# A change to a kernel

A Trainium2 kernel in raw Bass. Each change is traced through the code before it is run; then its result is given, and at the end why.

## The inputs

The reference program's inputs, by name, type and shape:

~~~text
x: float32 [32, 64, 128]
ctx_1024: float32 [32, 1601, 128]
mask_BxS2_ik0: int32 [32, 1601]
mask_1x1xSxS2_bk1: bool [1, 1, 64, 1601]
mask_BxSxS2_bk1: bool [32, 64, 1601]
L0_xattn_Wq: float32 [128, 128]
L0_xattn_bq: float32 [128]
L0_xattn_Wk: float32 [128, 128]
L0_xattn_bk: float32 [128]
L0_xattn_Wv: float32 [128, 128]
L0_xattn_bv: float32 [128]
L0_attn_W_to: float32 [64, 128]
L0_attn_log_decay: float32 [32]
L0_attn_frequencies: float32 [32]
L0_attn_W_from: float32 [128, 64]
L0_attn_ln1_g: float32 [128]
L0_attn_ln1_b: float32 [128]
L0_attn_ln3_g: float32 [128]
L0_attn_ln3_b: float32 [128]
L0_attn_W_ffn1: float32 [512, 128]
L0_attn_b_ffn1: float32 [512]
L0_attn_W_ffn2: float32 [128, 512]
L0_attn_b_ffn2: float32 [128]
L0_ffn_Wg: float32 [128, 16]
L0_ffn_w1: float32 [16, 128, 512]
L0_ffn_w2: float32 [16, 512, 128]
L1_xattn_Wq: float32 [128, 128]
L1_attn_W_attn: float32 [128, 256]
L1_attn_b_attn: float32 [256]
L1_attn_W_k2: float32 [128, 128]
L1_attn_b_k2: float32 [128]
L1_attn_W_proj: float32 [128, 128]
L1_attn_b_proj: float32 [128]
L1_ffn_uzman_embeddings: float32 [8, 128]
L1_ffn_W1: float32 [8, 128, 512]
L1_ffn_b1: float32 [8, 512]
L1_ffn_W2: float32 [8, 512, 128]
L1_ffn_b2: float32 [8, 128]
L1_ffn_onbellek_durumu: float32 [8]
L2_xattn_W_q: float32 [128, 128]
L2_xattn_W_k: float32 [128, 128]
L2_xattn_W_v: float32 [128, 128]
L2_xattn_W_o: float32 [128, 128]
L2_attn_W_in: float32 [512, 128]
L2_attn_conv_w: float32 [256, 1, 4]
L2_attn_conv_b: float32 [256]
L2_attn_W_x: float32 [96, 256]
L2_attn_W_dt: float32 [256, 64]
L2_attn_b_dt: float32 [256]
L2_attn_log_A: float32 [256, 16]
L2_attn_D_param: float32 [256]
L2_attn_W_out: float32 [128, 256]
L2_attn_ln_w: float32 [128]
L2_attn_ln_b: float32 [128]
L2_ffn_W_base: float32 [128, 128]
L2_ffn_b_base: float32 [128]
L2_ffn_Wd1: float32 [8, 128, 32]
L2_ffn_bd1: float32 [8, 32]
L2_ffn_Wd2: float32 [8, 32, 128]
L2_ffn_bd2: float32 [8, 128]
L2_ffn_Wa_down: float32 [8, 128, 64]
L2_ffn_ba_down: float32 [8, 64]
L2_ffn_Wa_up: float32 [8, 64, 128]
L2_ffn_ba_up: float32 [8, 128]
L3_xattn_Wq: float32 [128, 128]
L3_xattn_bq: float32 [128]
L3_xattn_Wk: float32 [128, 128]
L3_xattn_bk: float32 [128]
L3_xattn_Wv: float32 [128, 128]
L3_xattn_bv: float32 [128]
L3_attn_w_qkv: float32 [384, 128]
L3_attn_w_out: float32 [128, 128]
L3_ffn_w_gate: float32 [352, 128]
L3_ffn_w_up: float32 [352, 128]
L3_ffn_w_down: float32 [128, 352]
~~~

## The kernel

This version passes the check below. Parts that the changes do not touch are left out, as marked.

~~~python
from contextlib import ExitStack
import numpy as np
import concourse.bass as bass
from concourse import mybir
F32 = mybir.dt.float32
BF16 = mybir.dt.bfloat16
I32 = mybir.dt.int32
U32 = mybir.dt.uint32
U8 = mybir.dt.uint8
ALU = mybir.AluOpType
ACT = mybir.ActivationFunctionType
AX = mybir.AxisListType
P = 128
B, S, D = 32, 64, 128
# ... lines 15 to 36 left out
    def before(self, name, t, rounds=1):
# ... lines 38 to 81 left out
        self.core, self.nc, self.name, self.ctx = core, core.nc, name, ExitStack()
# ... lines 83 to 571 left out
        self.which = s.sb("which", [P, 8, P])
# ... lines 573 to 767 left out
                nc.vector.tensor_tensor(xs, pb[:, :].rearrange("p (i d) -> p i d", i=4), xs, ALU.add).then_inc(V.did("x"), 1)
        @block.scalar
        def _(act):
            ln_scalar(c, act, V, A, PE, tp)
            for g in range(0, G):
                act.wait_ge(*V.at("ln_T2"))
                act.wait_ge(*V.before("x", g))
                nc.scalar.copy(xg[:, :], c.xnT[:, bass.ds(512 * g, 512)]).then_inc(A.did("xg"), 1)
                act.wait_ge(*PE.at("v", g))
                nc.scalar.copy(v[:, :, :], pa[:, :].rearrange("p (i d) -> p i d", i=4)).then_inc(A.did("v"), 1)
                for i, tag in tiles:
                    if i:
                        heads_turned(c, act, h.sets[(i - 1) % 2], A, PE, tags[i - 1], g)
                    heads_exp(c, act, h.sets[i % 2], V, A, tag, g)
                heads_turned(c, act, h.sets[1], A, PE, tags[3], g)
def two_step_attention(c, name):
    G = NT // 4
    first_at = [i if i < 2 else 2 * i - 2 for i in range(NT)]
    jobs = []
    for i in range(NT + 3):
        jobs += [("second", i - 3)] * (i >= 3) + [("first", i)] * (i < NT)
    J = len(jobs)
    where = {job: p for p, job in enumerate(jobs)}
    GROUP = ("k", "q", "swapped", "shifted", "k2")
    def in_slot(p):
        units = [("back", p - 3)] if 0 <= p - 3 < J else []
        if 0 <= p - 4 < J:
            kind, i = jobs[p - 4]
            units += [("swap", i)] if kind == "first" else [("sumT", i)]
        if 0 <= p - 5 < J and jobs[p - 5][0] == "second":
            units += [("out", jobs[p - 5][1])]
        for g in range(1, G):
            m = p - (8 * g - 8)
            if 0 <= m < len(GROUP):
                units += [(GROUP[m], g)]
        return units
    SLOTS = J + 6
    units = [(n, 0) for n in GROUP] + sum([in_slot(p) for p in range(SLOTS)], [])
    ready = lambda i: i // 4
    with Stage(c, name) as s:
        nc, a = c.nc, c.a
        h = HeadRows(s, jobs, units)
        w, wp = s.sb("w", [P, 3, D]), s.sb("wp", [P, D])
        bias = s.sb("bias", [P, 3])
        bp = s.sb("bp", [P, D])
        causal, strict, gate = s.sb("causal", [P, S]), s.sb("strict", [P, S]), s.sb("gate", [P, 1])
        causal_b, strict_b, ident_b = s.sb("causal_b", [P, 8, S], BF16), s.sb("strict_b", [P, 8, S], BF16), s.sb("ident_b", [P, P], BF16)
        swap, shift = s.sb("swap", [P, P]), s.sb("shift", [P, P])
        qT, kT, k2T = (s.sb(n, [P, G, 512]) for n in ("qT", "kT", "k2T"))
        v, v_swapped = s.sb("v", [P, NT, H, DH + 1]), s.sb("v_swapped", [P, NT, H, DH + 1])
        v_shifted = s.sb("v_shifted", [P, NT, D])
        e, e_swapped = ([s.sb(f"{n}{u}", [P, H, DH + 1]) for u in range(4)] for n in ("e", "e_swapped"))
        y, y2, total, totalT = ([s.sb(f"{n}{u}", [P, D]) for u in range(m)] for n, m in (("y", 4), ("y2_", 2), ("total", 2), ("totalT", 2)))
        loaded, prepared, filled = s.sem("loaded"), s.sem("prepared"), s.sem("filled")
        v_made, e_made, y2_made, total_made = s.sem("v_made"), s.sem("e_made"), s.sem("y2_made"), s.sem("total_made")
        V = Steps(s.sem("vector_steps"), (1, LN_V))
        A = Steps(s.sem("scalar_steps"), (1, LN_A))
        PE = Steps(s.sem("tensor_steps"), (1, LN_P))
        tp = [h.turn[:, 0, :], h.turn[:, 1, :]]
        block = s.block()
        eights = lambda m: m.rearrange("p (h d) -> p h d", d=DH)
        @block.sync
        def _(sp):
            sp.dma_start(h.eight[:, :], a["c_eight_heads"]).then_inc(loaded, 16)
            sp.dma_start(w[:, :, :], a[f"{name}_w"].rearrange("n p d -> p n d")).then_inc(loaded, 16)
            sp.dma_start(bias[:, :], a[f"{name}_bias"]).then_inc(loaded, 16)
            sp.dma_start(wp[:, :], a[f"{name}_W_proj"]).then_inc(loaded, 16)
            sp.dma_start(bp[:, :], a[f"{name}_b_proj"].broadcast_to([P, D])).then_inc(loaded, 16)
            sp.dma_start(causal[:, :], a["c_causal"]).then_inc(loaded, 16)
            sp.dma_start(strict[:, :], a["c_strict"]).then_inc(loaded, 16)
            sp.dma_start(gate[:, :], a["c_gate"]).then_inc(loaded, 16)
            sp.dma_start(swap[:, :], a["c_swap"]).then_inc(loaded, 16)
            sp.dma_start(shift[:, :], a["c_shift"]).then_inc(loaded, 16)
        @block.gpsimd
        def _(pool):
            nc.gpsimd.memset(v[:, :, :, :], 1.0).then_inc(filled, 1)
            nc.gpsimd.memset(v_swapped[:, :, :, :], 1.0).then_inc(filled, 1)
            for u in range(4):
                nc.gpsimd.memset(e[u][:, :, :], 1.0).then_inc(filled, 1)
                nc.gpsimd.memset(e_swapped[u][:, :, :], 1.0).then_inc(filled, 1)
            pool.wait_ge(loaded, 160)
            nc.gpsimd.tensor_scalar(bp[:, :], bp[:, :], 2.0, None, ALU.mult).then_inc(filled, 1)
            pool.wait_ge(filled, 11)
            def values(g):
                pool.wait_ge(*V.at("ln_xn" if g >= 2 else "ln_xn0"))
                nc.gpsimd.tensor_copy(v[:, 4 * g:4 * g + 4, :, 0:DH], c.xn[:, 4 * g:4 * g + 4, :].rearrange("p i (h d) -> p i h d", d=DH))\
                    .then_inc(v_made, 1)
            values(0)
            for p, (kind, i) in enumerate(jobs):
                of = "k" if kind == "first" else "k2"
                pool.wait_ge(*h.read((of, ready(i))))
                rows_spread(c, pool, h, p, (kT if kind == "first" else k2T)[:, i // 4, P * (i % 4):P * (i % 4) + P])
                if p in (1, 7, 13):
                    values((p + 5) // 6)
        @block.tensor
        def _(pe):
            ln_tensor(c, pe, V, A, PE, tp)
            pe.wait_ge(loaded, 160)
            pe.wait_ge(*V.at("ln_T2"))
            pe.wait_ge(*A.at("ln_T3"))
            def of_group(kind, g):
                unit = (kind, g)
                pe.wait_ge(*h.free(unit))
                if kind in ("q", "k", "k2"):
                    weights, right = w[:, ("q", "k", "k2").index(kind), :], c.xnT[:, 512 * g:512 * g + 512]
                else:
                    weights = (swap if kind == "swapped" else shift)[:, :]
                    right = c.xn[:, 4 * g:4 * g + 4, :].rearrange("p i d -> p (i d)")
                nc.tensor.matmul(h.bank(unit), weights, right, start=True, stop=True).then_inc(h.misc_done, 1)
            def late(unit):
                kind, i = unit
                pe.wait_ge(*h.free(unit))
                to = h.bank(unit)[:, 0:P]
                if kind == "swap":
                    pe.wait_ge(e_made, i + 1)
                    nc.tensor.matmul(to.rearrange("p (h d) -> p h d", d=DH), swap[:, :], e[i % 4][:, :, 0:DH], start=True, stop=True)\
                        .then_inc(h.misc_done, 1)
                elif kind == "sumT":
                    pe.wait_ge(total_made, i + 1)
                    nc.tensor.transpose(to, total[i % 2][:, :], c.ident[:, :]).then_inc(h.misc_done, 1)
                else:
                    pe.wait_ge(*h.read(("sumT", i)))
                    nc.tensor.matmul(to, totalT[i % 2][:, :], wp[:, :], start=True, stop=True).then_inc(h.misc_done, 1)
            for kind in GROUP:
                of_group(kind, 0)
            pe.wait_ge(prepared, 1)
            for p in range(SLOTS):
                if p < J:
                    kind, i = jobs[p]
                    pe.wait_ge(*h.read(("q", ready(i))))
                    rows_scores(c, pe, h, p, qT[:, i // 4, P * (i % 4):P * (i % 4) + P], ident_b,
                                 (causal_b if kind == "first" else strict_b)[:, :, :].rearrange("p h k -> p (h k)"))
                if 0 <= p - 1 < J:
                    rows_turn(c, pe, h, p - 1)
                if 0 <= p - 2 < J:
                    kind, i = jobs[p - 2]
                    if kind == "first":
                        pe.wait_ge(v_made, i // 4 + 1)
                        pe.wait_ge(*h.read(("swapped", i // 4)))
                        rows_values(c, pe, h, p - 2, v[:, i, :, :], v_swapped[:, i, :, :])
                    else:
                        pe.wait_ge(*h.read(("swap", i)))
                        rows_values(c, pe, h, p - 2, e[i % 4], e_swapped[i % 4])
                for unit in in_slot(p):
                    if unit[0] == "back":
                        rows_back(c, pe, h, unit[1])
                    elif unit[0] in GROUP:
                        of_group(*unit)
                    else:
                        late(unit)
        @block.vector
        def _(dve):
            ln_vector(c, dve, V, A, PE, tp)
            dve.wait_ge(loaded, 160)
            dve.wait_ge(filled, 11)
            nc.vector.tensor_copy(causal_b[:, :, :], causal[:, :].unsqueeze(1).broadcast_to([P, 8, S]))
            nc.vector.tensor_copy(strict_b[:, :, :], strict[:, :].unsqueeze(1).broadcast_to([P, 8, S]))
            nc.vector.tensor_copy(ident_b[:, :], c.ident[:, :])
            nc.vector.memset(h.pv[:, :, 0:256], 0.0)
            nc.vector.tensor_tensor(c.x[:, :, :], c.x[:, :, :], bp[:, :].unsqueeze(1).broadcast_to([P, NT, D]), ALU.add)\
                .then_inc(prepared, 1)
            dve.wait_ge(prepared, 1)
            def of_group(kind, g):
                unit = (kind, g)
                dve.wait_ge(*h.done(unit))
                if kind == "q":
                    nc.vector.tensor_scalar(qT[:, g, :], h.bank(unit), bias[:, 0:1], DH ** -0.5, ALU.add, ALU.mult).then_inc(*h.reads(unit))
                else:
                    nc.vector.tensor_scalar(k2T[:, g, :], h.bank(unit), bias[:, 2:3], None, ALU.add).then_inc(*h.reads(unit))
            of_group("q", 0)
            of_group("k2", 0)
            for p in range(SLOTS + 1):
                if p < J:
                    rows_less(c, dve, h, p)
                for unit in in_slot(p - 1):
                    kind, i = unit
                    if kind == "out":
                        dve.wait_ge(*h.done(unit))
                        nc.vector.tensor_tensor(c.x[:, i, :], h.bank(unit)[:, 0:P], c.x[:, i, :], ALU.add).then_inc(*h.reads(unit))
                    elif kind in ("q", "k2"):
                        of_group(kind, i)
                if 0 <= p - 3 < J:
                    kind, i = jobs[p - 3]
                    if kind == "first":
                        rows_result(c, dve, h, p - 3, y[i % 4][:, :], None)
                        dve.wait_ge(*h.read(("back", p - 3)))
                        dve.wait_ge(*h.read(("shifted", i // 4)))
                        if i >= 4:
                            dve.wait_ge(h.valued, where["second", i - 4] + 1)
                        nc.vector.tensor_tensor(e[i % 4][:, :, 0:DH], eights(v_shifted[:, i, :]), eights(y[i % 4][:, :]), ALU.subtract)\
                            .then_inc(e_made, 1)
                    else:
                        rows_result(c, dve, h, p - 3, y2[i % 2][:, :], gate[:, 0:1])
                        dve.wait_ge(*h.read(("back", p - 3)))
                        if i >= 2:
                            dve.wait_ge(*h.done(("sumT", i - 2)))
                        nc.vector.tensor_tensor(total[i % 2][:, :], y[i % 4][:, :], y2[i % 2][:, :], ALU.add).then_inc(total_made, 1)
        @block.scalar
        def _(act):
            ln_scalar(c, act, V, A, PE, tp)
            act.wait_ge(loaded, 160)
            act.wait_ge(filled, 11)
            def read(unit):
                kind, i = unit
                if kind not in ("k", "swapped", "shifted", "swap", "sumT"):
                    return
                act.wait_ge(*h.done(unit))
                bank = h.bank(unit)
                if kind == "k":
                    nc.scalar.activation(kT[:, i, :], bank, ACT.Identity, bias=bias[:, 1:2]).then_inc(*h.reads(unit))
                elif kind == "swapped":
                    nc.scalar.copy(v_swapped[:, 4 * i:4 * i + 4, :, 0:DH], bank.rearrange("p (i h d) -> p i h d", i=4, d=DH))\
                        .then_inc(*h.reads(unit))
                elif kind == "shifted":
                    nc.scalar.copy(v_shifted[:, 4 * i:4 * i + 4, :].rearrange("p i d -> p (i d)"), bank).then_inc(*h.reads(unit))
                elif kind == "swap":
                    if i >= 4:
                        act.wait_ge(h.valued, where["second", i - 4] + 1)
                    nc.scalar.copy(e_swapped[i % 4][:, :, 0:DH], eights(bank[:, 0:P])).then_inc(*h.reads(unit))
                else:
                    if i >= 2:
                        act.wait_ge(*h.done(("out", i - 2)))
                    nc.scalar.copy(totalT[i % 2][:, :], bank[:, 0:P]).then_inc(*h.reads(unit))
            for kind in GROUP:
                read((kind, 0))
            for p in range(SLOTS + 1):
                for unit in in_slot(p - 1):
                    read(unit)
                if 0 <= p - 1 < J:
                    rows_copy(c, act, h, p - 1)
                if 0 <= p - 2 < J:
                    rows_take(c, act, h, p - 2)
                if p < J:
                    rows_exp(c, act, h, p)
def spectral_layer(c, name):
    F2 = P
    with Stage(c, name) as s:
        nc, a = c.nc, c.a
        cols = s.sb("cols", [P, 4])
        wto, wfrom = s.sb("wto", [P, F2]), s.sb("wfrom", [F2, D])
        w1, b1 = s.sb("w1", [P, 4 * D]), s.sb("b1", [P, 4])
# ... lines 1009 to 2011 left out
    I = 352
# ... lines 2013 to 2166 left out
def many_head_cross_attention(c, name):
# ... lines 2168 to 2174 left out
    with Stage(c, name) as s:
# ... lines 2176 to 2206 left out
        filled = s.sem("filled")
# ... lines 2208 to 2262 left out
        def _(pool):
            nc.gpsimd.memset(ones_b[:, :], 1.0).then_inc(filled, 1)
            for u in range(3):
                nc.gpsimd.memset(v[u][:, :, :, :], 1.0).then_inc(filled, 1)
            nc.gpsimd.memset(parts[:, :, :, :], 0.0).then_inc(filled, 1)
# ... lines 2268 to 2276 left out
        def _(pe):
# ... lines 2278 to 2285 left out
            pe.wait_ge(filled, 5)
# ... lines 2287 to 2494 left out
        def _(act):
            ln_scalar(c, act, V, A, PE, tp)
            act.wait_ge(filled, 5)
# ... lines 2498 to 2701 left out
def kernel(**inputs):
# ... lines 2703 to 2726 left out
    filled = lambda w: np.concatenate([w, np.zeros((P - w.shape[0],) + w.shape[1:], w.dtype)])
    arrays.update({
        "L0_attn_cols": np.stack([i[f"L0_attn_{n}"] for n in ("ln1_g", "ln1_b", "ln3_g", "ln3_b")], axis=1),
        "L0_attn_W_toT": filled(i["L0_attn_W_to"]).T, "L0_attn_W_fromT": filled(i["L0_attn_W_from"].T),
# ... lines 2731 to 2771 left out
~~~

## The check

Each version is built for the chip and then run in the instruction-level simulator with its race detector on. The run must end, and the outputs must be finite and agree with the reference within bounds. A version can fail by a data race, a semaphore race, a deadlock, NaN or inf, wrong values, a read of memory that it has not written, or a refusal by the build. The simulator fills memory that was never written with NaN and refuses most reads of bytes that still belong to an earlier tile. The race detector takes semaphore waits and drains, with what follows from them, as order. Queue order serves between TensorE's matmuls and transposes, except in the row-tile case below; on another engine it does not order a compute instruction's write after an earlier compute instruction's read, whatever the distance. It also counts as data races, when nothing orders them, two engines on one PSUM bank and 32-partition quadrant, reads included; two matmuls from different row tiles of one tiling mode into one bank and quadrant; and two Pool instructions in which different Q7 cores both read or both write the same 16 partitions, the cores being counted from each operand's start partition. A wait on an engine's compute instruction covers its earlier compute instructions. Most reads of SBUF or PSUM bytes last written under another tensor's name are refused, padding included.

## Change 1, to the kernel above

~~~diff
--- before.py
+++ after.py
@@ -848,6 +848,8 @@
             pool.wait_ge(loaded, 160)
             nc.gpsimd.tensor_scalar(bp[:, :], bp[:, :], 2.0, None, ALU.mult).then_inc(filled, 1)
             pool.wait_ge(filled, 11)
+            nc.gpsimd.tensor_tensor(bp[:, 0:4], bp[:, 0:4], bp[:, 4:8], ALU.pow).then_inc(filled, 1)
+            pool.wait_ge(filled, 12)
             def values(g):
                 pool.wait_ge(*V.at("ln_xn" if g >= 2 else "ln_xn0"))
                 nc.gpsimd.tensor_copy(v[:, 4 * g:4 * g + 4, :, 0:DH], c.xn[:, 4 * g:4 * g + 4, :].rearrange("p i (h d) -> p i h d", d=DH))\
~~~

### Trace

1. The diff has one hunk, in `block.gpsimd` of `two_step_attention`. It adds `nc.gpsimd.tensor_tensor(bp[:, 0:4], bp[:, 0:4], bp[:, 4:8], ALU.pow).then_inc(filled, 1)`, which touches SBUF tensor `bp` [P, D] fp32, columns 0 to 7, and semaphore `filled`. It also adds `pool.wait_ge(filled, 12)`. No PSUM bank and no new name is involved.

2. Count on `filled`. The memsets of `v` and `v_swapped` give 2. The loop `for u in range(4)` gives 2 each, so 8 more, total 10. The `tensor_scalar` by 2.0 gives 11. `pool.wait_ge(filled, 11)` therefore passes, the new instruction brings 12, and `pool.wait_ge(filled, 12)` passes. Pool waits on nothing new from another engine, so no cycle appears here.

3. Could the new increment confuse a wait at 11? The twelfth increment is issued only after Pool itself has seen 11. All increments come from Pool, so a value of 11 or more always means the first eleven are complete. The `filled` of `many_head_cross_attention` is created by its own `s.sem("filled")` and waits at 5. The semaphore question closes.

4. Operands. Output and `in0` are both `bp[:, 0:4]`, exactly the same elements, and `in1` is `bp[:, 4:8]`. All three are [128, 4] fp32 in SBUF, start at partition 0 and are 4-byte aligned. Each Q7 core works on its own 16 partitions. No PSUM operand is present. Whether `pow` is accepted for a two-tensor Pool instruction is a point on which the Trainium skill does not say; nothing printed refuses it.

5. Are the bytes written and ordered before this instruction? `bp` is loaded by DMA under that name, `pool.wait_ge(loaded, 160)` covers all ten DMAs at 16 each, and the doubling completes before `filled` reaches 11. The reads by the new instruction are therefore safe.

6. Who reads `bp` afterwards? The vector block has `dve.wait_ge(filled, 11)`, then the two mask copies, `ident_b`, `memset(h.pv...)`, and then `nc.vector.tensor_tensor(c.x[:, :, :], c.x[:, :, :], bp[:, :].unsqueeze(1).broadcast_to([P, NT, D]), ALU.add)`. That reads all 128 columns of `bp`, including 0 to 3. Before the change, `filled` = 11 was the doubling, the last write of `bp`. Now the last write is the increment to 12.

7. Does some other wait put the vector read after the new write? Between `dve.wait_ge(filled, 11)` and the read there is no further wait. `ln_vector` comes before, with its helper's lines left out; its call receives `V, A, PE, tp` and neither `filled` nor any Pool semaphore of this stage. Pool's later signals, `v_made` and those in `rows_spread`, are issued after the pow, but the vector engine consumes nothing from them before this add. The PE block waits for `prepared`, which follows the read. So no edge runs from the pow to the add.

8. Does an edge run the other way, add before pow? Pool goes from `filled` 11 straight to the pow, with no wait on `prepared`. Neither direction is ordered. Pool and Vector are independent engines, and the skill's architecture overview calls unsynchronised access to the same memory by them a real hazard. In simulated time the pow may well finish long before the layer norm ends, but that is timing and no order.

9. Scalar waits `filled` 11 as well, and its printed lines read `bias`, PSUM banks and heads, never `bp`. Nothing is lost there. The `values(0)` copy waits on `V` and touches `v` and `c.xn` only.

10. What values does the pow give? The base is 2·b[0..3] and the exponent 2·b[4..7]. With a negative base and a fractional exponent it is NaN, which the add would carry into `c.x`. With positive or zero bases it is finite but no longer the doubled bias. The bias values are not printed, so NaN depends on data, while a wrong bias in columns 0 to 3 is near certain.

11. Weighing: the unordered pair, Pool write of `bp[:, 0:4]` against Vector read of `bp`, exists on every schedule and does not depend on the inputs. NaN or wrong values stand behind it, NaN as the main rival if the bias has a negative entry and is checked first. A build refusal over `pow` remains a smaller possibility. The forecast is a data race.

Verdict before the run: it fails with a data race (chance of passing: 2 in 100).

### Result

The version failed with a data race.

~~~text
RaceCondition: Single-core race (core 0)
READ(L1_attn_bp) without proper synchronization with prior op WRITE(L1_attn_bp) which is Pool instruction #81, but this READ is only synchronized with Pool instructions through #80.
Prior Instruction I-4541 :  PL TensorTensor wait:S[L1_attn_filled]>=11 out=[dt.float32@L1_attn_bp_set:[[128, 128], [1, 4]]] in=[dt.float32@L1_attn_bp_set:[[128, 128], [1, 4]], dt.float32@L1_attn_bp_set+4:[[128, 128], [1, 4]]] op=AluOpType.pow  update:S[L1_attn_filled]++1
Current Instruction I-6854 : DVE TensorTensor out=[dt.float32@x_set:[[2048, 128], [1, 2048]]] in=[dt.float32@x_set:[[2048, 128], [1, 2048]], dt.float32@L1_attn_bp_set:[[128, 128], [0, 16], [1, 128]]] op=AluOpType.add  update:S[L1_attn_prepared]++1
~~~

## Trying a fix

Steps 6 to 8 found this fault: Pool #81, I-4541, is the pow, and I-6854 is the vector add, synchronised only through #80. Since step 10 expects wrong values, the repair must order the pow after the add; raising the vector wait to 12 would feed pow results into `c.x`.

~~~diff
--- before.py
+++ after.py
@@ -849,4 +849,5 @@
             nc.gpsimd.tensor_scalar(bp[:, :], bp[:, :], 2.0, None, ALU.mult).then_inc(filled, 1)
             pool.wait_ge(filled, 11)
+            pool.wait_ge(prepared, 1)
             nc.gpsimd.tensor_tensor(bp[:, 0:4], bp[:, 0:4], bp[:, 4:8], ALU.pow).then_inc(filled, 1)
             pool.wait_ge(filled, 12)
~~~

`prepared` reaches 1 when the add completes, so the pow writes `bp` after its last printed read and the doubled bias stays intact. The add needs only `filled` 11, already given, and the layer norm, whose calls receive no Pool semaphore. The risk is a left-out helper that needs Pool earlier, which would deadlock; the printed calls make that unlikely. A NaN from the pow would stay in `bp`, unread. Chance of passing: 93 in 100.

The patched version passed the check.

The run confirms that Pool's wait on `prepared` closes the race without a deadlock; the chip was not tried. It cures the fault, but the doubled bias stays intact only until the add has read it: the pow then changes columns that no printed line reads again. `values(0)` and `rows_spread` now also come after the vector preparation. "The add needs only `filled` 11" omits `dve.wait_ge(loaded, 160)`, also met before. That left-out helpers need no earlier Pool work was a guess; the run found no deadlock.

## Why change 1 failed

By the skill's architecture overview, the engines run in parallel and synchronise only through semaphores. Before the change the doubling was the last write of `bp`, and Vector's wait at 11 covered it. On a chip the hazard is real, since the add may read `bp` before, during or after the pow. Which of these would occur was not run.

The trace in hindsight. The forecast was right, and by the reported cause. Steps 6, 7 and 8 decided it. Step 10 is false in "With positive or zero bases it is finite": a zero base with a negative exponent gives infinity. Step 7 rested on left-out lines of `ln_vector`, and step 9 on unseen scalar helpers; the message confirms that no edge puts the pow before the add. The build accepted `pow` on Pool, which settles the doubt in step 4. No run settles the values of step 10: the patched version keeps the pow but runs it after the add, so its results do not reach `c.x`.

To carry over. When a change appends a write of a shared buffer after a counted increment, check each read on another engine against the new write: either the read is ordered after it, for instance by a wait that covers the new count, or the write is ordered after the read, for instance by a wait that covers the reader's completion. Which of the two is right depends on the value that the reader needs. A wait of the writing engine on its own count by itself orders no reader elsewhere.
